# A change to a kernel

A Trainium2 kernel in Tile for eight cores. Each change is traced through the code before it is run; then its result is given, and at the end why.

## The inputs

From the reference program:

~~~python
kernel_name = 'mk_seq_postln_d1_jaxref_r8_b71119'
~~~

The reference program's inputs, by name, type and shape, before any split over the cores:

~~~text
L0_attn_x: bfloat16 [4, 512, 128]
L0_attn_Wq: bfloat16 [128, 128]
L0_attn_Wk: bfloat16 [128, 128]
L0_attn_Wv: bfloat16 [128, 128]
L0_attn_Wg: bfloat16 [128, 128]
L0_attn_Wgk1: bfloat16 [128, 16]
L0_attn_Wgk2: bfloat16 [16, 128]
L0_attn_bgk2: bfloat16 [128]
L0_attn_gamma: bfloat16 [128]
L0_attn_beta: bfloat16 [128]
L0_attn_Wout: bfloat16 [128, 128]
L0_ffn_w1_w: bfloat16 [512, 128]
L0_ffn_w1_s: bfloat16 [512]
L0_ffn_w2_w: bfloat16 [512, 128]
L0_ffn_w2_s: bfloat16 [512]
L0_ffn_h1_w: bfloat16 [512, 512]
L0_ffn_h1_s: bfloat16 [512]
L0_ffn_h2_w: bfloat16 [512, 512]
L0_ffn_h2_s: bfloat16 [512]
L0_ffn_w3_w: bfloat16 [128, 512]
L0_ffn_w3_s: bfloat16 [128]
~~~

## The kernel

This version passes the check below.

~~~python
import ml_dtypes
import numpy as np
import concourse.bass as bass
from concourse import masks, mybir
from concourse.libnrt import CoreAddress, get_dma_mask_from_physical
from concourse.replica_groups import logical_to_physical_core_id
BF = mybir.dt.bfloat16
F32 = mybir.dt.float32
ACTF = mybir.ActivationFunctionType
ALU = mybir.AluOpType
GROUP = [list(range(8))]
def input_shard_spec():
    four = ("core_a", "core_b")
    spec = {"L0_attn_x": (four, None, None)}
    for w in ("w1", "w2"):
        spec["L0_ffn_%s_w" % w] = (four, None)
        spec["L0_ffn_%s_s" % w] = (four,)
    for w in ("h1", "h2"):
        spec["L0_ffn_%s_w" % w] = (four, "hbm")
        spec["L0_ffn_%s_s" % w] = (four,)
    spec["L0_ffn_w3_w"] = (None, four)
    return spec
def _constants():
    p = np.arange(128)
    head = p // 8
    eye = np.eye(128, dtype=np.float32)
    same = (head[:, None] == head[None, :]).astype(np.float32)
    later = (p[:, None] > p[None, :]).astype(np.float32)
    cols = dict(later=later, later_eye=later + eye, same=same, center=eye - 1.0 / 128, half=eye / 2, minus_half=-eye / 2)
    offsets, parts, at = {}, [], 0
    for name, a in cols.items():
        offsets[name] = (at, at + a.shape[1])
        at += a.shape[1]
        parts.append(a)
    table = np.concatenate(parts, axis=1).astype(ml_dtypes.bfloat16)
    masks = np.concatenate([np.zeros_like(same), same], axis=0).astype(ml_dtypes.bfloat16)
    return offsets, table, masks
def kernel(tc, ins, outs):
    nc = tc.nc
    out = outs[0][:]
    I = {k.replace("L0_", ""): v[:] for k, v in ins.items()}
    offsets, table_np, masks_np = _constants()
    first = float(ml_dtypes.bfloat16(0.996 * (128e-5) ** 0.5))
    second = float(ml_dtypes.bfloat16((128e-5 - first ** 2) ** 0.5))
    eps_parts = (first / 128, second / 128)
    table_d = nc.inline_tensor(table_np, name="const_table")
    masks_d = nc.inline_tensor(masks_np, name="const_masks")
    from contextlib import ExitStack
    ENG = mybir.EngineType
    with ExitStack() as ctx:
        sb = ctx.enter_context(tc.sbuf_pool(name="sb", bufs=1))
        ps = ctx.enter_context(tc.psum_pool(name="ps", bufs=1))
        def T(shape, dt=BF, name=None):
            return sb.tile(shape, dt, name=name)
        def bank(n, shape, dt=F32, name=None):
            return ps.tile(shape, dt, name=name, tag="bank%d" % n, bufs=1)
        pe, act, dve, pool, sp_ = nc.tensor, nc.scalar, nc.vector, nc.gpsimd, nc.sync
        WCOLS = 7 * 128
        H1, H2, W1, W2, W3 = 0, 256, 512, 640, 768
        every = T([128, 8, WCOLS], name="every")
        rest = [T([64, 8, 256], BF, name="rest%d" % h) for h in range(2)]
        sched = ctx.enter_context(ExitStack())
        sched.enter_context(tc.manual_schedule(engines={ENG.PE, ENG.DVE, ENG.Activation, ENG.Pool, ENG.SP}))
        pe_half = pe.snap(pe.partition_id() % 2)
        xt = T([128, 2, 2, 128], name="xt")
        tab = T([128, table_np.shape[1]], name="tab")
        mask = T([128, 128], name="mask")
        wgk1 = T([128, 128], name="wgk1")
        wgk2 = T([128, 128], name="wgk2")
        bmat = T([128, 128], name="bmat")
        wk, wq, wv, wg, wo = (T([128, 128], name=n) for n in ("wk", "wq", "wv", "wg", "wo"))
        wsh = T([128, WCOLS], name="wsh")
        srow = T([128, WCOLS], name="srow")
        gbt = T([128, 2], name="gbt")
        s3c = T([128, 1], name="s3c")
        zero = T([128, 512], BF, name="zero")
        dve.memset(wgk2[:], 0.0)
        dve.memset(wgk1[:], 0.0)
        dve.memset(zero[:], 0.0)
        dve.memset(bmat[:], 0.0)
        eye_t = T([128, 128], name="eye_t")
        pool.dma_start(out=wgk2[0:16, :], in_=I["attn_Wgk2"])
        pool.dma_start(out=bmat[0:1, :], in_=I["attn_bgk2"].unsqueeze(0))
        masks.make_identity(nc, eye_t[:])
        eye = eye_t[:]
        def row(src, at, times):
            r = src.unsqueeze(0).unsqueeze(1).to_broadcast((128, times, 128))
            return dict(out=srow[:, at:at + times * 128].rearrange("p (t c) -> p t c", t=times), in_=r)
        act.preload_act_table_set("natural_log_exp_and_others")
        act.dma_start(out=wgk1[:, 0:16], in_=I["attn_Wgk1"])
        sp_.dma_start(out=xt[:], in_=I["attn_x"][0].rearrange("(h p b) j -> p h b j", h=2, p=128, b=2))
        sp_.dma_start(out=wk[:], in_=I["attn_Wk"])
        sp_.dma_start(out=wv[:], in_=I["attn_Wv"])
        pool.dma_start(out=wq[:], in_=I["attn_Wq"])
        sp_.dma_start(out=wsh[:, H1:H1 + 256], in_=I["ffn_h1_w"])
        sp_.dma_start(out=wsh[:, H2:H2 + 256], in_=I["ffn_h2_w"])
        act.dma_start(**row(I["ffn_h1_s"], H1, 2))
        act.dma_start(**row(I["ffn_h2_s"], H2, 2))
        sp_.dma_start(out=s3c[:], in_=I["ffn_w3_s"].unsqueeze(1))
        sp_.dma_start(out=wsh[:, W1:W1 + 128], in_=I["ffn_w1_w"])
        sp_.dma_start(out=wsh[:, W2:W2 + 128], in_=I["ffn_w2_w"])
        sp_.dma_start(out=wsh[:, W3:W3 + 128], in_=I["ffn_w3_w"])
        sp_.dma_start(out=tab[:], in_=table_d[:, :])
        sp_.dma_start(out=wg[:], in_=I["attn_Wg"])
        sp_.dma_start(**row(I["ffn_w1_s"], W1, 1))
        sp_.dma_start(**row(I["ffn_w2_s"], W2, 1))
        sp_.dma_start(out=wo[:], in_=I["attn_Wout"])
        sp_.dma_start(out=gbt[:, 0:1], in_=I["attn_gamma"].unsqueeze(1))
        sp_.dma_start(out=gbt[:, 1:2], in_=I["attn_beta"].unsqueeze(1))
        def const(name):
            a, b = offsets[name]
            return tab[:, a:b]
        nones = T([128, 256], name="nones")
        meanc = T([128, 1], name="meanc")
        eps = T([128, 1], F32, name="eps")
        xo = T([128, 260], name="xo")
        xp_ = T([128, 256], name="xp_")
        gate = T([128, 257], F32, name="gate")
        cum = T([128, 257], F32, name="cum")
        dve.memset(nones[:], -1.0)
        dve.memset(meanc[:], 1.0 / 128)
        dve.memset(eps[:], 1e-5)
        nhalf = T([128, 2], F32, name="nhalf")
        epsc = T([128, 2], name="epsc")
        for n in range(2):
            dve.memset(epsc[:, n:n + 1], eps_parts[n])
        dve.memset(nhalf[:], -0.5)
        dve.memset(xo[:, 256:260], 0.0)
        dve.memset(gate[:, 256:257], 0.0)
        dve.memset(cum[:, 0:1], 1.0)
        for h in range(2):
            dve.memset(rest[h][:, 1:8, :], 0.0)
        warm = bank(7, [128, 512], F32, "warm")
        def heat(n, cols=512):
            for _ in range(n):
                pe.matmul(warm[:, 0:cols], zero[:, 0:128], zero[:, 0:cols], start=True, stop=True)
        heat(1)
        heat(1, 256)
        H = [slice(0, 128), slice(128, 256)]
        xo_ps = bank(4, [128, 256], BF, "xo_ps")
        for b in range(2):
            src = xt[:, bass.ds(pe_half, 1), 1 - b, :].rearrange("p o j -> p (o j)")
            pe.transpose(xo_ps[:, H[b]], src, eye)
        w1T_ps = bank(5, [128, 128], BF, "w1T_ps")
        pe.transpose(w1T_ps[:], wgk1[:], eye)
        xp_ps = bank(6, [128, 256], BF, "xp_ps")
        for b in range(2):
            pe.transpose(xp_ps[:, H[b]], xt[:, 0, 1 - b, :], eye)
        heat(1, 256)
        dve.tensor_copy(xo[:, 0:256], xo_ps[:])
        wgk1T = T([128, 128], name="wgk1T")
        act.mul(wgk1T[:], w1T_ps[:], -1.0)
        act.copy(xp_[:], xp_ps[:])
        own = xo[:, 0:256]
        own_e = xo[:, 128:256]
        own_o = xo[:, 0:128]
        own_shift = xo[:, 0:258].rearrange("p (s c) -> p s c", s=2)[:, :, 0:128]
        prev = [xp_[:, h] for h in H]
        wrepk = T([128, 8, 128], name="wrepk")
        wrepq = T([128, 8, 128], name="wrepq")
        for w, wr in ((wk, wrepk), (wq, wrepq)):
            pool.tensor_copy(
                wr[:].rearrange("i k (h v) -> i k h v", v=8),
                w[:].rearrange("i (h k) -> i k h", k=8).unsqueeze(3).to_broadcast((128, 8, 16, 8)),
            )
        pid = sp_.partition_id()
        sp_.dma_start(out=mask[:], in_=masks_d[bass.ds((pid % 2) * 128, 128), :])
        w12_ps = bank(5, [128, 128], F32, "w12_ps")
        pe.matmul(w12_ps[:], wgk1T[:], wgk2[:], start=True, stop=True)
        w12 = T([128, 128], name="w12")
        dve.tensor_copy(w12[:], w12_ps[:])
        w12r = T([128, 128], name="w12r")
        dve.tensor_tensor(w12r[:], w12_ps[:], w12[:], ALU.subtract)
        y_ps = bank(3, [128, 256], F32, "y_ps")
        pe.matmul(y_ps[:], bmat[:], nones[:], start=True, stop=False)
        v_ps = bank(4, [128, 256], F32, "v_ps")
        pe.matmul(v_ps[:], wv[:], own, start=True, stop=True)
        pe.matmul(y_ps[:], w12[:], own, start=False, stop=False)
        pe.matmul(y_ps[:], w12r[:], own, start=False, stop=True)
        vv = T([128, 2, 128], name="vv")
        act.copy(vv[:].rearrange("p b t -> p (b t)"), v_ps[:])
        krO, krE = [], []
        def krep(lst, at, cols, name):
            t = bank(at, [128, 4, 128], F32, name)
            g = len(lst)
            for n in range(4):
                pe.matmul(t[:, n, :], wrepk[:, 4 * g + n, :], cols, start=True, stop=True)
            lst.append(t)
        kv_o = T([128, 8, 128], name="kv_o")
        kv_e = T([128, 8, 128], name="kv_e")
        vge = T([128, 128], name="vge")
        def kvmul(dst, src, g, v):
            dve.tensor_tensor(dst[:, 4 * g:4 * g + 4], src[g][:], v.unsqueeze(1).to_broadcast((128, 4, 128)), ALU.mult)
        krep(krO, 0, own_o, "krO")
        yp_ps = bank(5, [128, 2, 128], F32, "yp_ps")
        for b in range(2):
            pe.matmul(yp_ps[:, b, :], nones[:, 0:128], bmat[:], start=True, stop=False)
            pe.matmul(yp_ps[:, b, :], prev[b], w12[:], start=False, stop=False)
            pe.matmul(yp_ps[:, b, :], prev[b], w12r[:], start=False, stop=True)
        ypf = yp_ps[:].rearrange("p b c -> p (b c)")
        krep(krO, 1, own_o, "krO")
        krep(krE, 2, own_e, "krE")
        a_own = T([128, 256], F32, name="a_own")
        e_own = T([128, 256], F32, name="e_own")
        l_own = T([128, 256], F32, name="l_own")
        sp = T([128, 256], F32, name="sp")
        for h in H:
            act.activation(a_own[:, h], y_ps[:, h], ACTF.Abs)
        for h in H:
            act.activation(e_own[:, h], a_own[:, h], ACTF.Exp, scale=-1.0)
        for h in H:
            act.activation(l_own[:, h], e_own[:, h], ACTF.Ln, bias=1.0)
        kvmul(kv_o, krO, 0, vv[:, 0, :])
        for h in H:
            dve.scalar_tensor_tensor(sp[:, h], y_ps[:, h], 0.0, l_own[:, h], ALU.max, ALU.add)
        a_prev = T([128, 256], F32, name="a_prev")
        e_prev = T([128, 256], F32, name="e_prev")
        l_prev = T([128, 256], BF, name="l_prev")
        r_prev = T([128, 256], BF, name="r_prev")
        act.activation(a_prev[:], ypf, ACTF.Abs)
        act.activation(gate[:, H[0]], sp[:, H[0]], ACTF.Exp, scale=-1.0 / 16)
        act.activation(gate[:, H[1]], sp[:, H[1]], ACTF.Exp, scale=-1.0 / 16)
        kvmul(kv_o, krO, 1, vv[:, 0, :])
        pair = T([128, 128], F32, name="pair")
        s3f = T([128, 1], F32, name="s3f")
        s3_eye = T([128, 128], name="s3_eye")
        s3_mean = T([128, 128], name="s3_mean")
        pool.tensor_copy(s3f[:], s3c[:])
        pool.tensor_scalar(s3_eye[:], eye, s3f[:], None, ALU.mult)
        pool.tensor_tensor(vge[:], vv[:, 1, :], gate[:, 0:128], ALU.mult)
        pool.tensor_tensor(pair[:], gate[:, 0:128], gate[:, 128:256], ALU.mult)
        qr = T([128, 8, 2, 128], name="qr")
        qp = {}
        def qrep(g):
            qp[g] = bank(g % 2, [128, 2, 2, 128], F32, "qp")
            for n in range(2):
                pe.matmul(qp[g][:, n], wrepq[:, 2 * g + n, :], own_shift, start=True, stop=True)
        def qcopy(g):
            act.copy(qr[:, 2 * g:2 * g + 2].rearrange("p k b t -> p (k b t)"), qp[g][:].rearrange("p k b t -> p (k b t)"))
        def qgate(g):
            pool.tensor_tensor(
                qr[:, 2 * g:2 * g + 2, 1, :], qr[:, 2 * g:2 * g + 2, 1, :],
                gate[:, 129:257].unsqueeze(1).to_broadcast((128, 2, 128)), ALU.mult,
            )
        wog = T([128, 128], name="wog")
        wob = T([128, 128], name="wob")
        gbf = T([128, 2], F32, name="gbf")
        wt_ps = bank(4, [128, WCOLS], BF, "wt_ps")
        mine = T([128, WCOLS], name="mine")
        qrep(0)
        krep(krE, 3, own_e, "krE")
        qrep(1)
        u_ps = []
        def ustart(g):
            u_ps.append(bank((6, 2)[g], [128, 4, 128], F32, "u_ps"))
            pe.matmul(u_ps[g][:], eye, kv_o[:, 4 * g:4 * g + 4], start=True, stop=False)
        def uend(g):
            pe.matmul(u_ps[g][:], eye, kv_e[:, 4 * g:4 * g + 4], start=False, stop=True)
        ustart(0)
        for n in range(6):
            pe.transpose(wt_ps[:, n * 128:(n + 1) * 128], wsh[:, n * 128:(n + 1) * 128], eye)
        qcopy(0)
        act.activation(e_prev[:], a_prev[:], ACTF.Exp, scale=-1.0)
        act.activation(r_prev[:], ypf, ACTF.Relu)
        act.activation(l_prev[:], e_prev[:], ACTF.Ln, bias=1.0)
        qcopy(1)
        qgate(0)
        pool.tensor_scalar(s3_mean[:], nones[:, 0:128], s3f[:], 1.0 / 128, ALU.mult, ALU.mult)
        pool.tensor_copy(gbf[:], gbt[:])
        qgate(1)
        kvmul(kv_e, krE, 0, vge[:])
        kvmul(kv_e, krE, 1, vge[:])
        kvp_ps = bank(7, [128, 2, 2, 128], F32, "kvp_ps")
        for b in range(2):
            pe.matmul(kvp_ps[:, 0, b, :], prev[b], wk[:], start=True, stop=True)
            pe.matmul(kvp_ps[:, 1, b, :], prev[b], wv[:], start=True, stop=True)
        uend(0)
        dl_ps = bank(5, [128, 2, 128], F32, "dl_ps")
        for b, first in ((0, "later"), (1, "later_eye")):
            for n, part in enumerate((r_prev, l_prev)):
                pe.matmul(dl_ps[:, b, :], const(first), part[:, 0:128], start=n == 0, stop=False)
                pe.matmul(dl_ps[:, b, :], const("later"), part[:, 128:256], start=False, stop=n == 1)
        qrep(2)
        ustart(1)
        uend(1)
        q_ps = bank(3, [128, 3, 128], F32, "q_ps")
        pe.matmul(q_ps[:, 0:2, :], wq[:], own, start=True, stop=True)
        pe.matmul(q_ps[:, 2, :], wk[:], own_e, start=True, stop=True)
        w3_ps = bank(5, [128, 128], F32, "w3_ps")
        pe.matmul(w3_ps[:], wsh[:, W3:W3 + 128], s3_eye[:], start=True, stop=False)
        pe.matmul(w3_ps[:], wsh[:, W3:W3 + 128], s3_mean[:], start=False, stop=True)
        qrep(3)
        kvsb = T([128, 2, 2, 128], name="kvsb")
        act.copy(kvsb[:], kvp_ps[:])
        decay = T([128, 2, 128], F32, name="decay")
        act.activation(decay[:], dl_ps[:], ACTF.Exp, scale=-1.0 / 16)
        qcopy(2)
        qq = T([128, 3, 128], name="qq")
        act.copy(qq[:], q_ps[:])
        act.copy(mine[:, W3:W3 + 128], w3_ps[:])
        vhat = T([128, 2, 128], name="vhat")
        pool.tensor_tensor(vhat[:], kvsb[:, 1], decay[:], ALU.mult)
        qgate(2)
        qk = T([128, 128], name="qk")
        pool.tensor_tensor(qk[:], qq[:, 2, :], qq[:, 1, :], ALU.mult)
        S = T([128, 8, 128], name="S")
        prod = T([128, 8, 2, 128], name="prod")
        def scan(k):
            dve.tensor_tensor_scan(S[:, k, :], pair[:], u_ps[k // 4][:, k % 4, :], 0.0, ALU.mult, ALU.add)
        def prods(k, n):
            dve.tensor_tensor(
                prod[:, k:k + n], S[:, k:k + n].unsqueeze(2).to_broadcast((128, n, 2, 128)), qr[:, k:k + n], ALU.mult,
            )
        o_ps = bank(7, [128, 260], F32, "o_ps")
        o_shift = o_ps[:, 0:258].rearrange("p (s c) -> p s c", s=2)[:, :, 0:128]
        def sums(k, n, last=False):
            for kk in range(k, k + n):
                pe.matmul(o_shift, const("center"), prod[:, kk], start=False, stop=last and kk == k + n - 1)
        for k in range(4):
            scan(k)
        g_ps = bank(6, [128, 256], F32, "g_ps")
        pe.matmul(g_ps[:], wg[:], own, start=True, stop=True)
        a_g = T([128, 256], BF, name="a_g")
        g_sb = T([128, 256], BF, name="g_sb")
        e_g = T([128, 256], F32, name="e_g")
        l_g = T([128, 256], BF, name="l_g")
        sig = T([128, 256], F32, name="sig")
        sg = T([128, 256], BF, name="sg")
        woT = T([128, 128], name="woT")
        rr = T([128, 256], name="rr")
        a0 = T([128, 128], name="a0")
        act.copy(g_sb[:], g_ps[:])
        qcopy(3)
        act.activation(a_g[:], g_sb[:], ACTF.Abs)
        dve.tensor_tensor_scan(cum[:, 1:129], pair[:], zero[:, 0:128], 1.0, ALU.mult, ALU.add)
        send = ctx.enter_context(ExitStack())
        cc = send.enter_context(tc.collective(replica_groups=GROUP, shared_outs=[every[:]], sems=1))
        pool.tensor_tensor(cum[:, 129:257], gate[:, 128:256], cum[:, 0:128], ALU.mult)
        qgate(3)
        prods(0, 4)
        dve.tensor_tensor(mine[:, 0:W3], wt_ps[:, 0:W3], srow[:, 0:W3], ALU.mult)
        st_bd = T([128, 128], BF, name="st_bd")
        st_ps = bank(4, [128, 128], F32, "st_ps")
        woT_ps = bank(0, [128, 128], BF, "woT_ps")
        pe.transpose(woT_ps[:], wo[:], eye)
        pe.matmul(o_ps[:], eye, zero[:, 0:260], start=True, stop=False)
        sums(0, 4)
        for b in range(2):
            pe.matmul(st_ps[:], kvsb[:, 0, b, :], vhat[:, b, :], start=b == 0, stop=b == 1)
        scan(4)
        dve.tensor_tensor(st_bd[:], st_ps[:], mask[:], ALU.mult)
        scan(5)
        scan(6)
        prods(4, 2)
        scan(7)
        prods(6, 1)
        prods(7, 1)
        a0_ps = bank(3, [128, 128], F32, "a0_ps")
        pe.matmul(a0_ps[:], const("same"), qk[:], start=True, stop=True)
        r_ps = bank(1, [128, 256], F32, "r_ps")
        pe.matmul(r_ps[:], st_bd[:], qq[:, 0:2, :].rearrange("p b t -> p (b t)"), start=True, stop=True)
        (recv,) = cc.sems
        inc = cc.remote_dma_broadcast_einops(every[:], mine[:], remote_sem=recv, repeat="R p f -> S p R f")
        cc.wait_inc(recv, inc, acquire=[every[:]])
        send.close()
        act.copy(woT[:], woT_ps[:])
        act.activation(e_g[:], a_g[:], ACTF.Exp, scale=-1.0)
        act.copy(a0[:], a0_ps[:])
        act.activation(l_g[:], e_g[:], ACTF.Ln, bias=1.0)
        act.copy(rr[:], r_ps[:])
        woc_ps = bank(0, [128, 128], F32, "woc_ps")
        pe.matmul(woc_ps[:], woT[:], const("center"), start=True, stop=True)
        sg_ps = bank(5, [128, 256], F32, "sg_ps")
        pe.matmul(sg_ps[:], const("half"), a_g[:], start=True, stop=False)
        pe.matmul(sg_ps[:], const("minus_half"), g_sb[:], start=False, stop=False)
        pe.matmul(sg_ps[:], eye, l_g[:], start=False, stop=True)
        act.activation(sig[:], sg_ps[:], ACTF.Exp, scale=-1.0)
        act.activation(wob[:], woc_ps[:], ACTF.Copy, scale=gbf[:, 1:2])
        act.activation(wog[:], woc_ps[:], ACTF.Copy, scale=gbf[:, 0:1])
        cr = T([128, 256], name="cr")
        dv = T([128, 128], name="dv")
        pool.tensor_tensor(dv[:], a0[:], vv[:, 1, :], ALU.mult)
        pool.tensor_tensor(cr[:], rr[:], cum[:, 1:257], ALU.mult)
        pool.tensor_tensor(sg[:], g_sb[:], sig[:], ALU.mult)
        sums(4, 2)
        pe.matmul(o_ps[:, 128:256], const("center"), dv[:], start=False, stop=False)
        sums(6, 1)
        pe.matmul(o_ps[:, 0:256], const("center"), cr[:], start=False, stop=False)
        sums(7, 1, True)
        xc_ps = bank(6, [128, 2, 128], F32, "xc_ps")
        junk = bank(2, [128, 512], F32, "junk")
        def keep_warm(n, cols=512):
            for _ in range(n):
                pe.matmul(junk[:, 0:cols], zero[:, 0:128], zero[:, 0:cols], start=True, stop=True)
        xres = T([128, 2, 128], F32, name="xres")
        for b in range(2):
            pe.matmul(xc_ps[:, b, :], xo[:, H[b]], const("center"), start=True, stop=False)
            pe.matmul(xc_ps[:, b, :], sg[:, H[b]], wob[:], start=False, stop=True)
        sq = T([128, 256], BF, name="sq")
        act.activation(sq[:], o_ps[:, 0:256], ACTF.Square)
        m = T([128, 256], BF, name="m")
        dve.tensor_tensor(m[:], o_ps[:, 0:256], sg[:], ALU.mult)
        dve.tensor_copy(xres[:].rearrange("p b j -> p (b j)"), xc_ps[:].rearrange("p b j -> p (b j)"))
        var_ps = bank(3, [128, 2], F32, "var_ps")
        a_ps = bank(1, [128, 2, 128], F32, "a_ps")
        for b in range(2):
            pe.matmul(var_ps[:, b:b + 1], sq[:, H[b]], meanc[:], start=True, stop=True)
        for b in range(2):
            pe.matmul(a_ps[:, b, :], m[:, H[b]], wog[:], start=True, stop=True)
        lnv = T([128, 2], F32, name="lnv")
        rstd = T([128, 2], F32, name="rstd")
        act.activation(lnv[:], var_ps[:], ACTF.Ln, bias=eps[:])
        act.activation(rstd[:], lnv[:], ACTF.Exp, scale=-0.5)
        xp = T([128, 2, 128], BF, name="xp")
        xsq = T([128, 2, 128], F32, name="xsq")
        ss1 = T([128, 2], F32, name="ss1")
        ln1 = T([128, 2], F32, name="ln1")
        rs1 = T([128, 2], F32, name="rs1")
        for b in range(2):
            dve.scalar_tensor_tensor(xp[:, b, :], a_ps[:, b, :], rstd[:, b:b + 1], xres[:, b, :], ALU.mult, ALU.add)
        for b in range(2):
            act.activation(xsq[:, b, :], xp[:, b, :], ACTF.Square, scale=128.0 ** -0.5, accum_out=ss1[:, b:b + 1])
        act.activation(ln1[:], ss1[:], ACTF.Ln, bias=eps[:])
        act.activation(rs1[:], ln1[:], ACTF.Exp, scale=-0.5)
        act.preload_act_table_set("silu_and_others")
        x1 = T([128, 2, 128], BF, name="x1")
        x1T_ps = [bank(n, [128, 128], BF, "x1T_ps") for n in (5, 7)]
        x1T = T([128, 256], BF, name="x1T")
        keep_warm(6)
        for b in range(2):
            dve.tensor_scalar(x1[:, b, :], xp[:, b, :], rs1[:, b:b + 1], None, ALU.mult)
            pe.transpose(x1T_ps[b][:], x1[:, b, :], eye)
        for b in range(2):
            dve.tensor_copy(
                x1T[:].rearrange("j (h b p) -> j h b p", h=2, b=2)[:, :, 1 - b, :], x1T_ps[b][:].rearrange("j (h p) -> j h p", h=2),
            )
        def wslot(rank, at):
            return every[:, rank, at:at + 128]
        hid = [[T([128, 4, 128], name="hid%d%d" % (n, b)) for b in range(2)] for n in range(3)]
        th = T([128, 2, 4, 128], name="th")
        at1 = [[(0, 2), (3, 4)], [(5, 7), (1, 6)]]
        for b in range(2):
            for q in range(2):
                p1 = bank(at1[b][q][0], [128, 2, 128], F32, "p1")
                p2 = bank(at1[b][q][1], [128, 2, 128], F32, "p2")
                for w, p, at in ((0, p1, W1), (1, p2, W2)):
                    for n in range(2):
                        pe.matmul(p[:, n, :], wslot(2 * (2 * q + n) + w, at), x1T[:, H[b]], start=True, stop=True)
                act.activation(th[:, b, 2 * q:2 * q + 2, :], p1[:], ACTF.Silu)
                dve.tensor_tensor(hid[0][b][:, 2 * q:2 * q + 2, :], th[:, b, 2 * q:2 * q + 2, :], p2[:], ALU.mult)
        act.preload_act_table_set("gelu_and_others")
        at2 = {(1, 0): (0, 3), (1, 1): (5, 1), (2, 0): (2, 4), (2, 1): (7, 6)}
        def layer(n, b, at):
            for q in range(2):
                acc = bank(at2[n, b][q], [128, 2, 128], F32, "acc%d%d" % (n, b))
                for o in range(2):
                    ob = 2 * q + o
                    for ib in range(4):
                        pe.matmul(acc[:, o, :], wslot(2 * ob + ib // 2, at + 128 * (ib % 2)), hid[n - 1][b][:, ib, :], start=ib == 0, stop=ib == 3)
                act.activation(hid[n][b][:, 2 * q:2 * q + 2, :], acc[:], ACTF.Gelu)
        layer(1, 0, H1)
        layer(1, 1, H1)
        layer(2, 0, H2)
        layer(2, 1, H2)
        cc = send.enter_context(tc.collective(replica_groups=GROUP, shared_outs=[r[:] for r in rest], sems=2))
        ysq = T([128, 130], F32, name="ysq")
        ss2 = T([128, 2], F32, name="ss2")
        rs2 = T([128, 2], F32, name="rs2")
        fin = [T([128, 128], BF, name="fin%d" % h) for h in range(2)]
        y3 = [bank(n, [128, 130], F32, "y3") for n in (0, 5)]
        for b in range(2):
            pe.matmul(y3[b][:, 128:130], nones[:, 0:128], epsc[:], start=True, stop=True)
            pe.matmul(y3[b][:, 0:128], x1T[:, H[b]], eye, start=True, stop=False)
            for ib in range(4):
                pe.matmul(y3[b][:, 0:128], hid[2][b][:, ib, :], wslot(2 * ib, W3), start=False, stop=ib == 3)
            act.activation(ysq[:], y3[b][:], ACTF.Square, scale=128.0 ** -0.5, accum_out=ss2[:, b:b + 1])
            pool.tensor_tensor(rs2[:, b:b + 1], ss2[:, b:b + 1], nhalf[:, 0:1], ALU.pow)
            dve.tensor_scalar(fin[b][:], y3[b][:, 0:128], rs2[:, b:b + 1], None, ALU.mult)
        rows = out.rearrange("a (h p b) j -> p (a h) (b j)", h=2, p=128, b=2)
        for arm in tc.SwitchCoreId(engines=[mybir.EngineType.Pool], n=128):
            rank = arm.logical % 8
            base = arm.logical - rank
            phys = [logical_to_physical_core_id(base + r, 0) for r in range(8)]
            dst = CoreAddress.from_physical(phys[0])
            mask_of = [get_dma_mask_from_physical(c, phys[0]) for c in phys]
            if rank:
                for h in range(2):
                    for b in range(2):
                        cc.remote_dma(
                            rest[h][:, rank, b * 128:b * 128 + 128], fin[h][64 * b:64 * b + 64, :], remote_sem=cc.sems[h],
                            pid=dst.pnc, routing_id=dst.rid, dma_engine_mask=mask_of[rank],
                        )
            else:
                total = 2 * sum(bin(mk).count("1") for mk in mask_of[1:])
                cc.wait_entry_barrier(synchronizes=[r[:] for r in rest])
                for h in range(2):
                    cc.wait_inc(cc.sems[h], total, acquire=[rest[h][:]])
        send.close()
        for h in range(2):
            nc.sync.dma_start(out=rows[64 * h:64 * h + 64, 0, :].rearrange("p (b j) -> b p j", b=2), in_=fin[h][:])
        for h in range(2):
            nc.sync.dma_start(out=rows[64 * h:64 * h + 64, 1:8, :], in_=rest[h][:, 1:8, :])
        sched.close()
~~~

## The check

Each version is built for the chip and then run in the instruction-level simulator with its race detector on. The run must end, and the outputs must be finite and agree with the reference within bounds. A version can fail by a data race, a semaphore race, a deadlock, NaN or inf, wrong values, a read of memory that it has not written, or a refusal by the build. The simulator fills memory that was never written with NaN and refuses most reads of bytes that still belong to an earlier tile. Tile gives a tile its slot at its first write; tiles of one tag take their slots in the order in which the code first writes them, while other ready work may be reordered; a deadlock over slots is found when the kernel is built. The race detector takes semaphore waits and drains, with what follows from them, as order. Queue order serves between TensorE's matmuls and transposes, except in the row-tile case below; on another engine it does not order a compute instruction's write after an earlier compute instruction's read, whatever the distance. It also counts as data races, when nothing orders them, two engines on one PSUM bank and 32-partition quadrant, reads included; two matmuls from different row tiles of one tiling mode into one bank and quadrant; and two Pool instructions in which different Q7 cores both read or both write the same 16 partitions, the cores being counted from each operand's start partition. A wait on an engine's compute instruction covers its earlier compute instructions. Most reads of SBUF or PSUM bytes last written under another tensor's name are refused, padding included.

## Change 1, to the kernel above

~~~diff
--- before.py
+++ after.py
@@ -266,23 +266,20 @@
         qcopy(1)
         qgate(0)
         pool.tensor_scalar(s3_mean[:], nones[:, 0:128], s3f[:], 1.0 / 128, ALU.mult, ALU.mult)
-        pool.tensor_copy(gbf[:], gbt[:])
         qgate(1)
         kvmul(kv_e, krE, 0, vge[:])
         kvmul(kv_e, krE, 1, vge[:])
+        uend(0)
         kvp_ps = bank(7, [128, 2, 2, 128], F32, "kvp_ps")
         for b in range(2):
             pe.matmul(kvp_ps[:, 0, b, :], prev[b], wk[:], start=True, stop=True)
             pe.matmul(kvp_ps[:, 1, b, :], prev[b], wv[:], start=True, stop=True)
-        uend(0)
         dl_ps = bank(5, [128, 2, 128], F32, "dl_ps")
         for b, first in ((0, "later"), (1, "later_eye")):
             for n, part in enumerate((r_prev, l_prev)):
                 pe.matmul(dl_ps[:, b, :], const(first), part[:, 0:128], start=n == 0, stop=False)
                 pe.matmul(dl_ps[:, b, :], const("later"), part[:, 128:256], start=False, stop=n == 1)
         qrep(2)
-        ustart(1)
-        uend(1)
         q_ps = bank(3, [128, 3, 128], F32, "q_ps")
         pe.matmul(q_ps[:, 0:2, :], wq[:], own, start=True, stop=True)
         pe.matmul(q_ps[:, 2, :], wk[:], own_e, start=True, stop=True)
@@ -290,6 +287,8 @@
         pe.matmul(w3_ps[:], wsh[:, W3:W3 + 128], s3_eye[:], start=True, stop=False)
         pe.matmul(w3_ps[:], wsh[:, W3:W3 + 128], s3_mean[:], start=False, stop=True)
         qrep(3)
+        ustart(1)
+        uend(1)
         kvsb = T([128, 2, 2, 128], name="kvsb")
         act.copy(kvsb[:], kvp_ps[:])
         decay = T([128, 2, 128], F32, name="decay")
@@ -297,10 +296,10 @@
         qcopy(2)
         qq = T([128, 3, 128], name="qq")
         act.copy(qq[:], q_ps[:])
-        act.copy(mine[:, W3:W3 + 128], w3_ps[:])
         vhat = T([128, 2, 128], name="vhat")
         pool.tensor_tensor(vhat[:], kvsb[:, 1], decay[:], ALU.mult)
         qgate(2)
+        pool.tensor_copy(gbf[:], gbt[:])
         qk = T([128, 128], name="qk")
         pool.tensor_tensor(qk[:], qq[:, 2, :], qq[:, 1, :], ALU.mult)
         S = T([128, 8, 128], name="S")
@@ -330,25 +329,31 @@
         rr = T([128, 256], name="rr")
         a0 = T([128, 128], name="a0")
         act.copy(g_sb[:], g_ps[:])
-        qcopy(3)
+        act.copy(mine[:, W3:W3 + 128], w3_ps[:])
         act.activation(a_g[:], g_sb[:], ACTF.Abs)
         dve.tensor_tensor_scan(cum[:, 1:129], pair[:], zero[:, 0:128], 1.0, ALU.mult, ALU.add)
         send = ctx.enter_context(ExitStack())
         cc = send.enter_context(tc.collective(replica_groups=GROUP, shared_outs=[every[:]], sems=1))
         pool.tensor_tensor(cum[:, 129:257], gate[:, 128:256], cum[:, 0:128], ALU.mult)
+        prods(0, 4)
+        st_bd = T([128, 128], BF, name="st_bd")
+        st_ps = bank(0, [128, 128], F32, "st_ps")
+        for b in range(2):
+            pe.matmul(st_ps[:], kvsb[:, 0, b, :], vhat[:, b, :], start=b == 0, stop=b == 1)
+        dve.tensor_tensor(st_bd[:], st_ps[:], mask[:], ALU.mult)
+        dve.tensor_tensor(mine[:, 0:W3], wt_ps[:, 0:W3], srow[:, 0:W3], ALU.mult)
+        r_ps = bank(5, [128, 256], F32, "r_ps")
+        pe.matmul(r_ps[:], st_bd[:], qq[:, 0:2, :].rearrange("p b t -> p (b t)"), start=True, stop=True)
+        act.copy(rr[:], r_ps[:])
+        qcopy(3)
+        cr = T([128, 256], name="cr")
+        pool.tensor_tensor(cr[:], rr[:], cum[:, 1:257], ALU.mult)
         qgate(3)
-        prods(0, 4)
-        dve.tensor_tensor(mine[:, 0:W3], wt_ps[:, 0:W3], srow[:, 0:W3], ALU.mult)
-        st_bd = T([128, 128], BF, name="st_bd")
-        st_ps = bank(4, [128, 128], F32, "st_ps")
-        woT_ps = bank(0, [128, 128], BF, "woT_ps")
+        woT_ps = bank(4, [128, 128], BF, "woT_ps")
         pe.transpose(woT_ps[:], wo[:], eye)
         pe.matmul(o_ps[:], eye, zero[:, 0:260], start=True, stop=False)
         sums(0, 4)
-        for b in range(2):
-            pe.matmul(st_ps[:], kvsb[:, 0, b, :], vhat[:, b, :], start=b == 0, stop=b == 1)
         scan(4)
-        dve.tensor_tensor(st_bd[:], st_ps[:], mask[:], ALU.mult)
         scan(5)
         scan(6)
         prods(4, 2)
@@ -357,8 +362,6 @@
         prods(7, 1)
         a0_ps = bank(3, [128, 128], F32, "a0_ps")
         pe.matmul(a0_ps[:], const("same"), qk[:], start=True, stop=True)
-        r_ps = bank(1, [128, 256], F32, "r_ps")
-        pe.matmul(r_ps[:], st_bd[:], qq[:, 0:2, :].rearrange("p b t -> p (b t)"), start=True, stop=True)
         (recv,) = cc.sems
         inc = cc.remote_dma_broadcast_einops(every[:], mine[:], remote_sem=recv, repeat="R p f -> S p R f")
         cc.wait_inc(recv, inc, acquire=[every[:]])
@@ -367,7 +370,6 @@
         act.activation(e_g[:], a_g[:], ACTF.Exp, scale=-1.0)
         act.copy(a0[:], a0_ps[:])
         act.activation(l_g[:], e_g[:], ACTF.Ln, bias=1.0)
-        act.copy(rr[:], r_ps[:])
         woc_ps = bank(0, [128, 128], F32, "woc_ps")
         pe.matmul(woc_ps[:], woT[:], const("center"), start=True, stop=True)
         sg_ps = bank(5, [128, 256], F32, "sg_ps")
@@ -377,15 +379,13 @@
         act.activation(sig[:], sg_ps[:], ACTF.Exp, scale=-1.0)
         act.activation(wob[:], woc_ps[:], ACTF.Copy, scale=gbf[:, 1:2])
         act.activation(wog[:], woc_ps[:], ACTF.Copy, scale=gbf[:, 0:1])
-        cr = T([128, 256], name="cr")
         dv = T([128, 128], name="dv")
         pool.tensor_tensor(dv[:], a0[:], vv[:, 1, :], ALU.mult)
-        pool.tensor_tensor(cr[:], rr[:], cum[:, 1:257], ALU.mult)
         pool.tensor_tensor(sg[:], g_sb[:], sig[:], ALU.mult)
+        pe.matmul(o_ps[:, 0:256], const("center"), cr[:], start=False, stop=False)
         sums(4, 2)
+        sums(6, 1)
         pe.matmul(o_ps[:, 128:256], const("center"), dv[:], start=False, stop=False)
-        sums(6, 1)
-        pe.matmul(o_ps[:, 0:256], const("center"), cr[:], start=False, stop=False)
         sums(7, 1, True)
         xc_ps = bank(6, [128, 2, 128], F32, "xc_ps")
         junk = bank(2, [128, 512], F32, "junk")
@@ -398,9 +398,9 @@
             pe.matmul(xc_ps[:, b, :], sg[:, H[b]], wob[:], start=False, stop=True)
         sq = T([128, 256], BF, name="sq")
         act.activation(sq[:], o_ps[:, 0:256], ACTF.Square)
+        act.copy(xres[:].rearrange("p b j -> p (b j)"), xc_ps[:].rearrange("p b j -> p (b j)"))
         m = T([128, 256], BF, name="m")
         dve.tensor_tensor(m[:], o_ps[:, 0:256], sg[:], ALU.mult)
-        dve.tensor_copy(xres[:].rearrange("p b j -> p (b j)"), xc_ps[:].rearrange("p b j -> p (b j)"))
         var_ps = bank(3, [128, 2], F32, "var_ps")
         a_ps = bank(1, [128, 2, 128], F32, "a_ps")
         for b in range(2):
~~~

### Trace

1. Hunks in order.
- `gbf` copy leaves its place between `s3_mean` and `qgate(1)`; `uend(0)` (bank 6) moves ahead of the `kvp_ps` matmuls (bank 7).
- `ustart(1)`/`uend(1)` (bank 2) move from after `qrep(2)` to after `qrep(3)`.
- The ACT copy of `mine[:, W3:...]` (reads bank 5) moves behind the `g_sb` copy; the `gbf` copy lands after `qgate(2)`.
- `st_ps` goes from bank 4 to 0, `r_ps` from 1 to 5, `woT_ps` from 0 to 4. The state chain, `rr`, and Pool `cr` run earlier; `qcopy(3)` follows `rr`, `qgate(3)` follows `cr`.
- `o_ps` additions are reordered: `cr`, 4, 5, 6, `dv`, 7.
- `xres` is copied from `xc_ps` by ACT instead of DVE, ahead of `m`.

2. Does early `uend(0)` block PE? It reads `kv_e[:, 0:4]` from `kvmul(kv_e, krE, 0, vge[:])`. That needs `krE[0]`, issued earlier, and `vge`, whose Pool write needs `vv` and `gate`. None needs `kvp_ps`. The accumulation opened by `ustart(0)` in bank 6 sees no other bank 6 write. Closed.

3. Late `ustart(1)`: `u_ps.append(bank((6, 2)[g], ...))` with g=1 takes bank 2 after `krE[0]`, released by the first `kv_e` multiply. Before it PE runs `q_ps` (bank 3, freed by the second `kv_e` multiply), `w3_ps` (bank 5, freed by `decay`), and `qrep(3)` (bank 1, freed by `qcopy(1)`). ACT reaches `decay` after `qcopy(1)` and `kvsb`, whose inputs PE issued already. The first reader of `u_ps[1]` is `scan(4)`, later. No cycle.

4. Bank 0 in write order: `krO`, qp0, qp2, `st_ps`, `woc_ps`. `st_ps` waits for `qcopy(2)`, which precedes `qq` and `g_sb` on ACT. Its operands are `kvsb` (ACT) and `vhat` (Pool, before `qgate(2)`). `woc_ps` waits for DVE's `st_bd`, issued before `scan(4)`. Both `st_ps` matmuls are adjacent, with `start=b == 0`, so no foreign clear intervenes.

5. Bank 5: `dl_ps`, `w3_ps`, `r_ps`, `sg_ps`. `r_ps` waits for the W3 copy. ACT order is `g_sb`, W3 copy, `a_g`, `rr`, `qcopy(3)`: the release precedes the `rr` wait. Could the `g_sb` copy stall it? `g_ps` takes bank 6 after scans 0 to 3, which need only `pair` and `u_ps[0]`. DVE is not waiting on ACT's later work there. Closed by `act.copy(mine[:, W3:W3 + 128], w3_ps[:])` standing before `rr`.

6. DVE order: scans 0–3, `cum` scan, `prods(0, 4)`, `st_bd`, `mine`, `scan(4)`. `prods(0, 4)` reads `qr[:, 0:4]`, that is groups 0 and 1, whose copies and gates are early; it needs nothing of group 3. `st_bd` needs `mask` and `st_ps`. PE then issues `r_ps`, ACT `rr`, Pool `cr`, then `qgate(3)`. `prods(6, 1)` waits for that gate, far behind `st_bd`. The chain DVE→PE→ACT→Pool→DVE only moves forward.

7. Bank 4: `woT_ps` waits for DVE's `mine[:, 0:W3]` reading `wt_ps`. DVE reaches it without needing `woT` or `o_ps`. PE then zeroes bank 7 after `kvsb` released `kvp_ps`. Bank 1 loses `r_ps`; `a_ps` now follows qp3, released by `qcopy(3)`. The banks agree.

8. Is `cr` complete when read? It reads `rr` and `cum[:, 1:257]`: columns 1–128 from the DVE scan, 129–256 from the preceding Pool instruction. Tile generates waits for both, and all Pool operands start at partition 0, so the same cores hold them. `rr` and `cr` are named before use.

9. The broadcast reads all of `mine`: 0:768 from DVE and 768:896 from ACT. Both writes are still issued before `cc.remote_dma_broadcast_einops`, and neither waits on it. The recv wait still uses `inc`; no semaphore line changes.

10. `o_ps`: the `start=True` zero matmul covers 260 columns first; every addition follows with `start=False`, and `sums(7, 1, True)` remains last. Addition order changes only fp32 rounding. `dv` and `cr` need `a0`, `rr` and `cum`, none derived from `o_ps`. Good.

11. `gbf` is read first by ACT at `wob`, long after its new Pool write; `gbt` is unmodified.

12. ACT's `xres` copy reads PSUM bank 6 and writes F32 SBUF, both legal by the Trainium skill's PSUM page. `xc_ps` needs `sg` and `wob`, both earlier. `sq` and `m` read bank 7 from two engines as before, under Tile's bank dependency. `xp` on DVE gets a cross-engine wait on `xres`. No untracked access appears.

13. SBUF names and sizes are unchanged. The riskiest new access is `r_ps` in bank 5 between `w3_ps` and `sg_ps`; the W3 copy ahead of `rr` on ACT, and `rr` ahead of `l_g` and `sig`, close it. No fault was found; the forecast is a pass.

Verdict before the run: it passes the check (chance of passing: 92 in 100).

### Result

The version passed the check.

## Why change 1 passed

A near version deadlocked:

~~~text
concourse.bass_interp.DeadlockException: Deadlock detected!
Tile r_ps_377 (needed by I-378, InstMatmult from kernel.py::346) is waiting for a slot of tag 'bank1' of pool 'ps' (bufs=1); all of that tag's slots are held by qp_325.
If the tiles on a line above must be live at the same time, raise bufs= for their tag or give some of them another tag.
Core 0, ins I-379, InstTensorCopy from kernel.py::347 deadlocked waiting for instruction I-378, InstMatmult from kernel.py::346 to complete in instruction I-379
Core 0, ins I-380, InstTensorCopy from kernel.py::239 deadlocked waiting for instruction I-379, InstTensorCopy from kernel.py::347 to start in instruction I-380
[cut]
~~~

From that version to this one:

~~~diff
--- before.py
+++ after.py
@@ -343,5 +343,5 @@
         dve.tensor_tensor(st_bd[:], st_ps[:], mask[:], ALU.mult)
         dve.tensor_tensor(mine[:, 0:W3], wt_ps[:, 0:W3], srow[:, 0:W3], ALU.mult)
-        r_ps = bank(1, [128, 256], F32, "r_ps")
+        r_ps = bank(5, [128, 256], F32, "r_ps")
         pe.matmul(r_ps[:], st_bd[:], qq[:, 0:2, :].rearrange("p b t -> p (b t)"), start=True, stop=True)
         act.copy(rr[:], r_ps[:])
~~~

The near version shows a break one line away: the bank given to `r_ps`. The change puts `act.copy(rr[:], r_ps[:])` ahead of `qcopy(3)` on ACT, so the tile that held the bank of `r_ps` must be finished before `rr`.

In bank 5 that tile is `w3_ps`. Its last reader, `act.copy(mine[:, W3:W3 + 128], w3_ps[:])`, now stands right after the `g_sb` copy and before `rr`, so the slot comes free.

The near version differs only in `bank(1, ...)`. `qrep(3)` writes `qp` into `g % 2`, bank 1, and only `qcopy(3)` reads it. The message says `r_ps_377` waits for 'bank1', held by `qp_325`; I-379 waits for I-378, and I-380 waits for I-379 to start. By the hunk's line numbers I-379, at line 347, is the `rr` copy. Line 239 is the copy inside `qcopy`, and the only such call behind `rr` is `qcopy(3)`, so that is I-380. The matmul then needs a slot that only a copy queued behind its own reader can release.

In the starting kernel `r_ps` also sat in bank 1, but there `qcopy(3)` came before `rr`. The deciding rule, one slot per bank tag (`bufs=1`) held until its readers finish, comes from the code and the message.

On a chip. No chip run of this version is shown, and a pass in the simulator leaves that open.

The trace in hindsight. The forecast was right. Step 5 decided it: it lists bank 5 as `dl_ps`, `w3_ps`, `r_ps`, `sg_ps` and closes on the W3 copy standing before `rr`. Step 7 recounts bank 1 without `r_ps`, which is what separates this version from the near one, though it does not say that bank 1 would have closed a cycle. The pass settles, for the build and the simulator, the slot orders in banks 0, 2, 4 and 5 and the forward chain of step 6. None of the steps rested on left-out lines.

To carry over. When a copy out of a single-slot PSUM bank is moved ahead of another copy on the same in-order engine, check that the last reader of the bank's previous tile is queued before the moved copy, not behind it.
